# A change to a kernel

A Trainium2 kernel in raw Bass. Each change is traced through the code before it is run; then its result is given, and at the end why.

## The inputs

From the reference program:

~~~python
kernel_name = 'mk_sandwich_d1_jaxref_r8_65a3ac'
~~~

The reference program's inputs, by name, type and shape:

~~~text
L0_attn_x: float32 [8, 512, 128]
L0_attn_Wq: float32 [128, 128]
L0_attn_bq: float32 [128]
L0_attn_Wk: float32 [128, 128]
L0_attn_bk: float32 [128]
L0_attn_Wv: float32 [128, 128]
L0_attn_bv: float32 [128]
L0_attn_Wo: float32 [128, 128]
L0_attn_bo: float32 [128]
L0_attn_attn_scale: float32 [1]
L0_ffn_gate_w: float32 [16, 128]
L0_ffn_gate_b: float32 [16]
L0_ffn_We1: float32 [16, 128, 64]
L0_ffn_be1: float32 [16, 64]
L0_ffn_We2: float32 [16, 64, 128]
L0_ffn_be2: float32 [16, 128]
L0_ffn_We3: float32 [16, 128, 64]
L0_ffn_be3: float32 [16, 64]
L0_ffn_ws1: float32 [128, 128]
L0_ffn_bs1: float32 [128]
L0_ffn_ws2: float32 [128, 128]
L0_ffn_bs2: float32 [128]
L0_ffn_ws3: float32 [128, 128]
L0_ffn_bs3: float32 [128]
~~~

## The kernel

This version passes the check below. Parts that the changes do not touch are left out, as marked.

~~~python
from contextlib import ExitStack
import numpy as np
import concourse.bass as bass
from concourse import mybir
F32 = mybir.dt.float32
F32R = mybir.dt.float32r
BF16 = mybir.dt.bfloat16
ALU = mybir.AluOpType
ACT = mybir.ActivationFunctionType
AX = mybir.AxisListType
P = 128
B, T, C = 8, 512, 128
NT = T // P
CHUNK = 64
H, D = 16, 8
G, HG = 4, 4
E, INTER = 16, 64
NP = 1 + E // 2
EG = 4
VW = 32
# ... lines 21 to 23 left out
ROWS = 3 * HG * D
ROWS_SHIFTED = ROWS + 2 * HG
# ... lines 26 to 35 left out
STAGE = ("xT", "q", "k", "v")
FIRST_USES = [u for u in USES if u not in TAIL]
LAST_USES = [u for u in USES if u not in STAGE]
ROUTED_EARLY = B - 2
LAST = B - 1
GROUP_DMAS = 2 + 2 * HG
def use_number(b, name):
    if b is None:
        return STAGE.index(name)
    after_prologue = len(STAGE)
    after_first = after_prologue + len(FIRST_USES)
    if isinstance(b, int) and b == 0:
        return after_prologue + FIRST_USES.index(name)
    if isinstance(b, int) and b == B - 1:
        return after_first + len(USES) * (B - 2) + LAST_USES.index(name)
    if isinstance(b, int) and b == B:
        return after_first + len(USES) * (B - 2) + len(LAST_USES) + TAIL.index(name)
    return b * len(USES) + (after_first - len(USES) + USES.index(name))
IDENT, MASK, SEL, TRI, REV = 0, P, 2 * P, 2 * P + (NP - 1) * P, 2 * P + (NP - 1) * P + EG * EG
ONES = REV + E
NCONST = ONES + HG
# ... lines 57 to 80 left out
def block_kernel(nc, x, w_attn, cols, w13, w2, b13, gate_w, rows, be2, const, out):
    ctx = ExitStack()
    with ctx:
        def sb(name, shape, dt=F32):
            return ctx.enter_context(nc.sbuf_tensor(name, shape, dt))
        def sem(name):
            return ctx.enter_context(nc.semaphore(name))
        xall = sb("xall", [P, B * NT, C])
        cst = sb("cst", [P, NCONST])
# ... lines 90 to 93 left out
        wa_hi = sb("wa_hi", [P, 4, C], F32R)
        wa_lo = sb("wa_lo", [P, 4, C], F32R)
# ... lines 96 to 110 left out
        km = sb("km", [P, G, HG, T], F32R)
# ... lines 112 to 114 left out
        xnT_hi = sb("xnT_hi", [P, T], F32R)
        xnT_lo = sb("xnT_lo", [P, T], F32R)
        qk_f = sb("qk_f", [P, 2, T])
        qk_split = sb("qk_split", [P, 2, 2, T], F32R)
        vraw = sb("vraw", [P, NT, C])
# ... lines 120 to 129 left out
        xfT_hi = [sb(f"xfT_hi{i}", [P, T], F32R) for i in range(2)]
        xfT_lo = [sb(f"xfT_lo{i}", [P, T], F32R) for i in range(2)]
        xfT_kept = nc.dram_tensor("xfT_kept", [2, P, B * T], F32, kind="Internal").ap()
        xfs_hi = sb("xfs_hi", [P, T], F32R)
        xfs_lo = sb("xfs_lo", [P, T], F32R)
        lmax = sb("lmax", [P, NT])
        after = sb("after", [P, 5, T])
# ... lines 137 to 145 left out
        y_n = ptf[:, 10, :].rearrange("p (t c) -> p t c", t=NT)
        out_sb = ptf[:, 11, :].rearrange("p (t c) -> p t c", t=NT)
        kmf = km[:, :, :, :].rearrange("p g j t -> p (g j) t")
# ... lines 149 to 153 left out
        router_tiles = [xn[:, :, :].rearrange("p t c -> p (t c)"), vraw[:, :, :].rearrange("p t c -> p (t c)"),
                        qk_f[:, 0, :], qk_f[:, 1, :]]
        router_groups = [wa[:, i, :] for i in range(4)]
        rm = [sb(f"rm{i}", [P, B * NT]) for i in range(4)]
        ps_a = [ctx.enter_context(nc.psum_tensor(f"ps_a{i}", [P, 1024], F32)) for i in range(2)]
        ps_b = [ctx.enter_context(nc.psum_tensor(f"ps_b{i}", [P, 512], F32)) for i in range(2)]
        ps_o = ctx.enter_context(nc.psum_tensor("ps_o", [P, 512], F32))
        ps_m = ctx.enter_context(nc.psum_tensor("ps_m", [P, 512], F32))
# ... lines 162 to 167 stand in the diff
        attn_weights, small_hi = sem("attn_weights"), sem("small_hi")
        weights_hi, weights_lo = sem("weights_hi"), sem("weights_lo")
        operands_cleared, ones_placed, half_set = sem("operands_cleared"), sem("ones_placed"), sem("half_set")
        scores_ready, maxes_done = sem("scores_ready"), sem("maxes_done")
# ... lines 172 to 175 left out
        misc_ready, misc_evacuated = sem("misc_ready"), sem("misc_evacuated")
        xT_hi, onT_hi, xfT_hi_done = sem("xT_hi"), sem("onT_hi"), sem("xfT_hi_done")
# ... lines 178 to 183 left out
        qk_lower_done, v_placed = sem("qk_lower_done"), sem("v_placed")
# ... lines 185 to 188 left out
        y_evacuated, yT_ready, y_normed = sem("y_evacuated"), sem("yT_ready"), sem("y_normed")
        router_step, cT_in_psum, cT_ready = sem("router_step"), sem("cT_in_psum"), sem("cT_ready")
        xf_saved, combine_ready, comb_hi, km_zeroed = sem("xf_saved"), sem("combine_ready"), sem("comb_hi"), sem("km_zeroed")
        xf_in = [sem("xf_in0"), sem("xf_in1")]
        wait_carrier = [sem("wait_carrier_dve"), sem("wait_carrier_pool")]
        out_ready, stored = sem("out_ready"), sem("stored")
# ... lines 195 to 197 left out
        def batch_of(b, width):
            return bass.ds(b * width, width) if not isinstance(b, int) else slice(b * width, (b + 1) * width)
        def third(part):
            if part == 0:
                hi, lo = (w[:, :, :].rearrange("p b c -> p (b c)") for w in (w2_hi, w2_lo))
                return hi, lo, w2_raw
            hi, lo = (w[:, part - 1, :, :].rearrange("p b c -> p (b c)") for w in (w13_hi, w13_lo))
            return hi, lo, w13_raw[:, NP * P * (part - 1):NP * P * part]
# ... lines 206 to 208 left out
        def _(sp):
            sp.sem_inc(xf_saved, 1)
            sp.sem_inc(stored, 1)
            sp.dma_start(xall[:, 0:NT, :], x_dram[:, 0:NT, :]).then_inc(x_first, 16)
            sp.dma_start(wa[:, :, :], w_attn).then_inc(wattn_in, 16)
            sp.dma_start(cst[:, :], const).then_inc(const_in, 16)
            sp.dma_start(col[:, 0:5], cols).then_inc(const_in, 16)
            sp.dma_start(row[:, :], rows).then_inc(const_in, 16)
            sp.dma_start(gw[:, :], gate_w).then_inc(const_in, 16)
            sp.dma_start(be[:, :], be2).then_inc(const_in, 16)
            sp.dma_start(b13c[:, :, :], b13).then_inc(const_in, 16)
            sp.dma_start(xall[:, NT:, :], x_dram[:, NT:, :]).then_inc(x_rest, 16)
            sp.dma_start(w2_raw, w2).then_inc(w_in, 16)
# ... lines 222 to 229 stand in the diff
                    sp.wait_ge(st_ready, s * (G * NV) + (NV * (g + 1) - G * NV))
                rows_of = HG * D
                sp.dma_start(qd[0:2 * rows_of, g, :].bitcast(F32),
# ... lines 233 to 238 stand in the diff
                                 qk_split[own, 1, 0, :].bitcast(F32).unsqueeze(1).broadcast_to([D, 2, T])
                                 ).then_inc(kq_in[g], 16)
                    sp.dma_start(km[2 * rows_of + D * j:2 * rows_of + D * (j + 1), g, j, :].bitcast(F32),
                                 qk_split[own, 1, 1, :].bitcast(F32)).then_inc(kq_in[g], 16)
            for g in range(G):
                place_group(0, g)
            def save_xf(b, number):
                sp.wait_ge(misc_evacuated, number + 1)
                sp.dma_start(xfT_kept[0, :, batch_of(b, T)], xfs_hi[:, :].bitcast(F32)).then_inc(xf_saved, 16)
                sp.dma_start(xfT_kept[1, :, batch_of(b, T)], xfs_lo[:, :].bitcast(F32)).then_inc(xf_saved, 16)
            def load_xf(b, parity):
                if not (isinstance(b, int) and b < 2):
                    sp.wait_ge(h3_ready, (b - 1) * NP)
                sp.dma_start(xfT_hi[parity][:, :].bitcast(F32), xfT_kept[0, :, batch_of(b, T)]).then_inc(xf_in[parity], 16)
                sp.dma_start(xfT_lo[parity][:, :].bitcast(F32), xfT_kept[1, :, batch_of(b, T)]).then_inc(xf_in[parity], 16)
            def store_out(b):
                sp.wait_ge(out_ready, b + 1)
                sp.dma_start(out_dram[:, batch_of(b, NT), :], out_sb).then_inc(stored, 16)
            for g in range(G):
                place_group(1, g)
            with sp.Fori(1, B - 1) as b:
                for g in range(G):
                    place_group(b + 1, g)
                save_xf(b - 1, use_number(b, "xfT"))
            sp.wait_ge(xf_saved, 32 * (B - 2) + 1)
            load_xf(0, 0)
            load_xf(1, 1)
            save_xf(B - 2, use_number(LAST, "xfT"))
            load_xf(2, 0)
            save_xf(LAST, use_number(B, "xfT"))
            sp.wait_ge(xf_saved, 32 * B + 1)
            with sp.Fori(0, B // 2 - 2) as i:
# ... lines 271 to 276 left out
            for b in range(B - 3, B):
                store_out(b)
            sp.wait_ge(stored, 16 * B + 1)
        @block.tensor
# ... lines 281 to 288 stand in the diff
                return nc.tensor.matmul(dst, lhs_lo, rhs_hi, start=False, stop=stop)
            def transpose_tiles(number, src):
                claim_misc(number)
                for t in range(NT):
# ... lines 293 to 306 stand in the diff
                n6 = b * (G * NU) + (g * NU + u)
                if not (isinstance(b, int) and b == 0 and g == 0 and u < 2):
                    pe.wait_ge(maxes_done, n6 - 1)
                if u == 0:
                    pe.wait_ge(kq_in[g], b * (16 * GROUP_DMAS) + 16 * GROUP_DMAS)
                width = T - P * t
                pitch = 512 if width > 256 else width
                a = ps_a[u % 2]
                for i, j in enumerate(heads):
                    o = i * pitch
                    nc.tensor.matmul(a[:, o:o + width], qd[0:ROWS, g, P * t:P * t + P], km[0:ROWS, g, j, P * t:T],
                                     start=True, stop=False)
                    last = nc.tensor.matmul(a[:, o:o + P], ident_bf[:, :], mask_bf[:, :], start=False, stop=True)
                last.then_inc(scores_ready, 1)
            def shift_rows(b, g):
# ... lines 322 to 325 left out
                for t in range(NT):
                    last = nc.tensor.transpose(ps_b[0][0:2 * HG, P * t:P * t + P], shift[:, t, :], ident)
                last.then_inc(shift_in_psum, 1)
            def scores_T(b, g, v):
# ... lines 330 to 338 left out
                bank = ps_b[exp_bank(v)]
                for i, j in enumerate(heads):
                    last = nc.tensor.matmul(bank[:, i * width:i * width + width],
                                            km[0:ROWS_SHIFTED, g, j, P * k:P * k + P],
                                            qd[0:ROWS_SHIFTED, g, 0:width], start=True, stop=True)
                last.then_inc(st_ready, 1)
            def values(b, g, k):
# ... lines 346 to 352 left out
                for j in range(HG):
                    last = nc.tensor.matmul(ps_o[32 * j:32 * j + VW, 0:width], vaug[:, k, HG * g + j, :],
                                            pt[:, k, j, T - width:T], start=k == NT - 1, stop=k == 0)
                last.then_inc(pv_done, 1)
            def o_transposes(b, t, number):
# ... lines 358 to 360 left out
                for g in range(G):
                    last = nc.tensor.transpose(ps_m[:, P * g:P * g + P], o_raw[:, g, P * t:P * t + P], ident)
                last.then_inc(misc_ready, 1)
            def logits(b, number):
                claim_misc(number)
                for t in range(NT):
                    hi, lo = xfs_hi[:, P * t:P * t + P], xfs_lo[:, P * t:P * t + P]
                    last = three_pass(ps_m[:, E * t:E * t + E], hi, lo, gw_hi[:, :], gw_lo[:, :])
                last.then_inc(misc_ready, 1)
            def iteration(b, tail, stage):
                def use(name):
                    return use_number(b, name)
                for g in range(G):
# ... lines 374 to 376 left out
                    def scores_ahead(m):
                        if ahead[m]:
                            scores(*ahead[m])
                    scores_ahead(0)
# ... lines 381 to 391 left out
                    scores_ahead(1)
# ... lines 393 to 396 left out
                    scores_ahead(2)
                    if has_before:
                        values(*before, 0)
# ... lines 400 to 414 stand in the diff
                        transpose_tiles(use("onT"), on)
                    if g == 2 and stage:
                        project_tokens(use("v"), 2, xnT_hi, xnT_lo)
                    if g == 3 and tail:
                        pe.wait_ge(xf_ready, b)
                        transpose_tiles(use("xfT"), xf)
# ... lines 421 to 428 stand in the diff
                    values(b, g, 3)
                    if g == 3 and tail:
                        logits(b - 1, use("logits"))
            pe.wait_ge(const_in, 96)
            pe.wait_ge(xn_ready, 1)
            transpose_tiles(use_number(None, "xT"), xn)
            pe.wait_ge(attn_weights, 2)
            project_T(use_number(None, "q"), 0)
# ... lines 437 to 442 stand in the diff
                scores(0, 1, u)
            shift_rows(0, 0)
            iteration(0, tail=False, stage=True)
# ... lines 446 to 448 left out
            def unit(b, p, par, down_prev):
# ... lines 450 to 457 left out
                three_pass(ps_h1[par], w13_hi[:, 0, p, :], w13_lo[:, 0, p, :], xs_hi, xs_lo
# ... lines 459 to 461 left out
                last = three_pass(ps_h3[par], w13_hi[:, 1, p, :], w13_lo[:, 1, p, :], xs_hi, xs_lo)
                if p >= 1:
                    if p == 1:
                        pe.wait_ge(cT_ready, b + 1)
                    last = nc.tensor.matmul(ps_c[par][:, :], sel[:, P * (p - 1):P * p], cT[b_parity(b, par, p)],
                                            start=True, stop=True)
                last.then_inc(h3_ready, 1)
# ... lines 469 to 472 left out
            def down(b, p, par):
# ... lines 474 to 481 left out
                last = three_pass(ps_y[:, :], w2_hi[:, p, :], w2_lo[:, p, :], h_hi[p % 3], h_lo[p % 3],
                                  start=p == 0, stop=p == NP - 1)
                last.then_inc(down_done, 1)
            def y_transposes(b):
                pe.wait_ge(y_evacuated, b + 1)
                pe.wait_ge(cT_ready, min(b + 3, B) if isinstance(b, int) else b + 3)
                for t in range(NT):
                    last = nc.tensor.transpose(ps_m[:, P * t:P * t + P], y_sb[:, P * t:P * t + P], ident)
                last.then_inc(yT_ready, 1)
            def c_transposes(b):
                pe.wait_ge(combine_ready, b + 1)
                for t in range(NT):
                    last = nc.tensor.transpose(ps_m[0:2 * E, P * t:P * t + P], comb[:, t, :], ident)
                last.then_inc(cT_in_psum, 1)
            def rest_of_last(b, p):
                if (b, p) in ((0, 0), (0, 1), (0, 3), (0, 4)):
                    t = ((0, 0), (0, 1), (0, 3), (0, 4)).index((b, p))
                    pe.wait_ge(cT_ready, 1 if t < 2 else 2)
                    o_transposes(LAST, t, use_number(B, f"otr{t}"))
                if (b, p) == (0, 6):
# ... lines 502 to 512 stand in the diff
                        3: use_number(B, "logits")}[b]
            def expert_batch(b, parity):
                for p in range(NP):
                    unit(b, p, (parity + p) % 2, not (isinstance(b, int) and b == 0) or p >= 2)
                    if isinstance(b, int) and b == 0 and p == 0:
                        for k in (2, 1, 0):
                            values(LAST, G - 1, k)
                        claim_misc(last_misc_before_c(0) + 1)
# ... lines 521 to 524 left out
                        rest_of_last(b, p)
                    if p == 2 and not (isinstance(b, int) and b == LAST):
                        if isinstance(b, int):
                            claim_misc(last_misc_before_c(b + 1) + 1)
# ... lines 529 to 535 stand in the diff
            for b in range(3):
                expert_batch(b, b % 2)
            with pe.Fori(0, (B - 4) // 2) as i:
                expert_batch(i * 2 + 3, 1)
                expert_batch(i * 2 + 4, 0)
            expert_batch(LAST, 1)
            down(B - 1, NP - 2, (B - 1 + NP - 2) % 2)
            down(B - 1, NP - 1, (B - 1 + NP - 1) % 2)
            y_transposes(B - 1)
        @block.scalar
        def _(act):
# ... lines 547 to 566 stand in the diff
                nc.scalar.activation(qd[ROWS:ROWS_SHIFTED, g, :], ps_b[0][0:2 * HG, :], ACT.Identity
                                     ).then_inc(shift_placed, 1)
            def exponentials(b, g, v):
                k, heads = EXP_UNITS[v]
# ... lines 571 to 576 left out
                nc.scalar.activation(pt[:, k, heads[0]:heads[0] + len(heads), T - width:T], src, ACT.Exp
                                     ).then_inc(exps_done, 1)
            def evacuate_o(b, g):
                act.wait_ge(pv_done, (b * G + g) * NT + NT)
                nc.scalar.activation(o_raw[:, g, :], ps_o[:, :], ACT.Identity).then_inc(o_evacuated, 1)
            def gate_exponentials(first, after_last, number):
                act.wait_ge(misc_evacuated, number + 1)
                ge = gexp[:, first:after_last, :, :].rearrange("p b t e -> p (b t e)")
                nc.scalar.activation(ge, ge, ACT.Exp).then_inc(gate_exp, 1)
            def split_experts(part):
                if part == 0:
                    act.wait_ge(w_in, 32)
                    for dst, src in ((gw_hi, gw), (be_hi, be)):
                        nc.scalar.activation(dst[:, :], src[:, :], ACT.Identity).then_inc(weights_hi, 1)
                    nc.scalar.activation(sel[:, :], cst[0:2 * E, SEL:TRI], ACT.Identity).then_inc(weights_hi, 1)
                dst, _, src = third(part)
                nc.scalar.activation(dst, src, ACT.Identity).then_inc(weights_hi, 1)
            def iteration(b, tail, stage):
                def use(name):
                    return use_number(b, name)
# ... lines 597 to 626 left out
            nc.scalar.activation(wa_hi[:, :, :], wa[:, :, :], ACT.Identity).then_inc(attn_weights, 1)
            act.wait_ge(const_in, 96)
            nc.scalar.activation(ident_bf[:, :], cst[:, IDENT:IDENT + P], ACT.Identity).then_inc(small_hi, 1)
            nc.scalar.activation(mask_bf[:, :], cst[:, MASK:MASK + P], ACT.Identity).then_inc(small_hi, 1)
            nc.scalar.activation(col[:, 5:6], col[:, 0:1], ACT.Identity, scale=col[:, 4:5]).then_inc(small_hi, 1)
            split_hi(use_number(None, "xT"), xnT_hi[:, :], 0.0, xT_hi)
            act.wait_ge(small_hi, 3)
            read_qk(0, use_number(None, "q"), 0)
            read_qk(0, use_number(None, "k"), 1)
            read_v(0, use_number(None, "v"))
# ... lines 637 to 641 left out
            def silu_tile(b, p, par):
# ... lines 643 to 646 left out
                nc.scalar.activation(silu[p % 3], ps_h1[par], ACT.Silu, bias=b13c[:, 0, p:p + 1]).then_inc(silu_done, 1)
            def hidden_hi(b, p):
# ... lines 649 to 652 left out
                nc.scalar.activation(h_hi[p % 3], hbuf[p % 3], ACT.Identity).then_inc(h_hi_done, 1)
            def evacuate_y(b):
                act.wait_ge(down_done, b * NP + NP)
                nc.scalar.activation(y_sb, ps_y[:, :], ACT.Identity, bias=col[:, 3:4]).then_inc(y_evacuated, 1)
            def evacuate_c(b, parity):
                if not (isinstance(b, int) and b < 2):
                    act.wait_ge(down_done, (b - 1) * NP)
                act.wait_ge(cT_in_psum, b + 1)
                nc.scalar.activation(cT[parity], ps_m[0:2 * E, :], ACT.Identity).then_inc(cT_ready, 1)
# ... lines 662 to 671 stand in the diff
                    if isinstance(b, int) and b < 3:
                        rest_of_last(b, p)
                    if p == 2 and not (isinstance(b, int) and b == 0):
                        evacuate_y(b - 1)
                    if p == 3 and not (isinstance(b, int) and b == LAST):
# ... lines 677 to 682 left out
            evacuate_o(LAST, G - 1)
# ... lines 684 to 689 left out
            expert_batch(LAST, 1)
# ... lines 691 to 693 left out
        def _(dve):
            def norm_stats(i, count, tiles):
# ... lines 696 to 699 left out
                for t in range(NT):
                    last = nc.vector.bn_aggr(mv[:, i, t, :], bst[:, i, t, :])
                last.then_inc(moments[i], 1)
            def normalise(i, count, tiles, dst, done):
                dve.wait_ge(rstds[i], count + 1)
                for t in range(NT):
                    last = nc.vector.tensor_scalar(dst[:, t, :], tiles(t), mv[:, i, t, 0:1], rstd[:, i, t:t + 1],
                                                   ALU.subtract, ALU.mult)
                last.then_inc(done, 1)
# ... lines 709 to 712 left out
            def split_lo(dst, hi, hi_done, count, bias=0.0):
                dve.wait_ge(hi_done, count + 1)
                nc.vector.scalar_tensor_tensor(dst, ps_m[:, :], bias, hi.bitcast(F32), ALU.add, ALU.subtract
                                               ).then_inc(misc_evacuated, 1)
# ... lines 717 to 727 left out
            def normalise_o(b, t, number):
                dve.wait_ge(misc_ready, number + 1)
# ... lines 730 to 732 left out
                nc.vector.tensor_tensor(on[:, t, :].rearrange("p (h d) -> p h d", d=D), heads[:, :, 0:D],
                                        rsum[:, t, :].unsqueeze(2).broadcast_to([P, H, D]), ALU.mult
                                        ).then_inc(misc_evacuated, 1)
            def add_bo(number):
                dve.wait_ge(misc_ready, number + 1)
                nc.vector.tensor_tensor(att[:, :, :], ps_m[:, :].rearrange("p (t c) -> p t c", t=NT),
                                        row[:, 0:C].unsqueeze(1).broadcast_to([P, NT, C]), ALU.add
                                        ).then_inc(misc_evacuated, 1)
            def shift_logits(b, number):
                dve.wait_ge(misc_ready, number + 1)
# ... lines 743 to 745 left out
                nc.vector.tensor_tensor(gexp[:, batch_of(b, 1), :, :].rearrange("p a t e -> p (a t) e"), lg, lmax[:, :].unsqueeze(2).broadcast_to([P, NT, E]),
                                        ALU.subtract).then_inc(misc_evacuated, 1)
            def split_experts(part):
                dve.wait_ge(weights_hi, 4 + part)
# ... lines 750 to 754 left out
                nc.vector.tensor_tensor(lo, src, hi.bitcast(F32), ALU.subtract).then_inc(weights_lo, 1)
# ... lines 756 to 762 left out
            def route(part, first, after_last):
# ... lines 764 to 766 left out
                s, pairs, a, b_ = (r[:, 0:n * E].rearrange("p (t e) -> p t e", e=E) for r in router_tiles)
# ... lines 768 to 781 left out
                if part == "softmax":
                    dve.wait_ge(gate_exp, 1 if first == 0 else 2)
# ... lines 784 to 830 left out
            def early_route(g, m):
                if (g, m) == (1, 0):
                    dve.wait_ge(v_placed, B * G)
                    dve.wait_ge(qk_lower_done, 2 * B)
                    dve.wait_ge(xn_ready, B)
                    dve.wait_ge(attn_weights, 2)
                    route("softmax", 0, ROUTED_EARLY)
                for place, part in (((1, 3), "pairs"), ((2, 2), "group sums"), ((2, 4), "ranks"),
                                    ((2, 5), "group mask"), ((3, 1), "first"), ((3, 3), "second"), ((3, 4), "weights")):
                    if (g, m) == place:
                        route(part, 0, ROUTED_EARLY)
                if (g, m) == (3, 4):
                    combine(0)
            def iteration(b, tail, stage, stage_norm):
                def use(name):
                    return use_number(b, name)
                for g in range(G):
                    for m in range(NU):
                        if units_ahead(b, g, stage, m):
                            maxima(*units_ahead(b, g, stage, m))
                        if m == 0:
                            if g == 1 and stage_norm:
# ... lines 853 to 858 left out
                        if m == 1:
                            if g == 0 and stage:
                                split_lo(xnT_lo[:, :], xnT_hi[:, :], xT_hi, b + 1)
                            if g == 2 and tail:
                                dve.wait_ge(misc_evacuated, use("oproj") + 1)
                                norm_stats(1, b - 1, tile_in(att))
# ... lines 865 to 871 stand in the diff
                                normalise(2, b - 1, x_tile(b - 1), xf, xf_ready)
                        if m == 3:
                            if g == 0 and tail:
                                normalise_o(b - 1, 0, use("otr0"))
                            if g == 2 and tail:
                                normalise(1, b - 1, tile_in(att), attn_n, attn_normed)
                        if m == 4 and g == 0 and tail:
                            normalise_o(b - 1, 1, use("otr1"))
                        if m == 5:
                            if g == 0 and tail:
                                normalise_o(b - 1, 2, use("otr2"))
                            if g == 1 and tail:
                                split_lo(oT_lo[:, :], oT_hi[:, :], onT_hi, b - 1, col[:, 2:3])
                            if g == 3 and tail:
                                split_lo(xfs_lo[:, :], xfs_hi[:, :], xfT_hi_done, b - 1)
# ... lines 887 to 893 left out
            norm_stats(0, 0, x_tile(0))
            dve.wait_ge(attn_weights, 1)
            nc.vector.tensor_tensor(wa_lo[:, :, :], wa[:, :, :], wa_hi[:, :, :].bitcast(F32), ALU.subtract
# ... lines 897 to 902 stand in the diff
            for u in range(NU):
                maxima(0, 0, u)
            for u in range(NU // 2):
                maxima(0, 1, u)
            iteration(0, tail=False, stage=True, stage_norm=True)
            with dve.Fori(1, B - 2) as b:
                iteration(b, tail=True, stage=True, stage_norm=True)
            iteration(B - 2, tail=True, stage=True, stage_norm=False)
            iteration(B - 1, tail=True, stage=False, stage_norm=False)
            def hidden(b, p, par):
# ... lines 913 to 917 left out
                if p == 0:
                    nc.vector.scalar_tensor_tensor(hbuf[0], ps_h3[par], b13c[:, 1, 0:1], silu[0], ALU.add, ALU.mult
                                                   ).then_inc(h_done, 1)
                    return
                nc.vector.scalar_tensor_tensor(gated[p % 3], ps_h3[par], b13c[:, 1, p:p + 1], silu[p % 3],
                                               ALU.add, ALU.mult).then_inc(gated_done, 1)
                dve.wait_ge(gated_done, b * (NP - 1) + p)
                nc.vector.tensor_tensor(hbuf[p % 3], ps_c[par][:, :], gated[p % 3], ALU.mult).then_inc(h_done, 1)
            def y_tiles(t):
                return ps_m[:, P * t:P * t + P]
            def rest_of_last(b, p):
                if (b, p) in ((0, 0), (0, 1), (0, 3), (0, 4)):
                    t = ((0, 0), (0, 1), (0, 3), (0, 4)).index((b, p))
                    normalise_o(LAST, t, use_number(B, f"otr{t}"))
                if (b, p) == (0, 6):
                    split_lo(oT_lo[:, :], oT_hi[:, :], onT_hi, LAST, col[:, 2:3])
                if (b, p) == (0, 8):
                    add_bo(use_number(B, "oproj"))
# ... lines 936 to 957 stand in the diff
                    if p == 1 and not (isinstance(b, int) and b == LAST):
# ... lines 959 to 969 stand in the diff
                expert_batch(i * 2 + 3, 1)
                expert_batch(i * 2 + 4, 0)
            expert_batch(LAST, 1)
# ... lines 973 to 978 stand in the diff
                pool.sem_inc(wait_carrier[1], 1)
            def inverse_deviation(i, count):
                pool.wait_ge(moments[i], count + 1)
                carry_wait()
                nc.gpsimd.tensor_scalar(ve[:, i, :], mv[:, i, :, 1], EPS, 1.0, ALU.add, ALU.mult
                                        ).then_inc(eps_added[i], 1)
                pool.wait_ge(eps_added[i], count + 1)
                nc.gpsimd.tensor_tensor(rstd[:, i, :], ve[:, i, :], halfneg[:, :], ALU.pow).then_inc(rstds[i], 1)
                pool.wait_ge(rstds[i], count + 1)
            def qk_lower(s, number, which):
                pool.wait_ge(misc_evacuated, number + 1)
                nc.gpsimd.tensor_tensor(qk_split[:, which, 1, :], qk_f[:, which, :],
                                        qk_split[:, which, 0, :].bitcast(F32), ALU.subtract).then_inc(qk_lower_done, 1)
                pool.wait_ge(qk_lower_done, s * 2 + (which + 1))
            def place_v(s, g, number):
                pool.wait_ge(misc_evacuated, number + 1)
# ... lines 995 to 997 left out
                nc.gpsimd.tensor_scalar(vaug[:, :, HG * g:HG * (g + 1), 0:D],
                                        vraw[:, :, D * HG * g:D * HG * (g + 1)].rearrange("p t (h d) -> p t h d", d=D),
                                        1.0, 1.0, ALU.mult, ALU.mult).then_inc(v_placed, 1)
                pool.wait_ge(v_placed, s * G + (g + 1))
            def mask_exponentials(b, g, upper):
# ... lines 1003 to 1006 left out
                d = T - P
                for part in range(2):
                    v = pt[CHUNK * part:CHUNK * (part + 1), k, :, d + CHUNK * part:d + CHUNK * (part + 1)]
                    nc.gpsimd.affine_select(out=v, in_=v, compare_op=ALU.is_ge, fill=0.0, base=0,
                                            pattern=[[0, 2], [0, HG], [1, CHUNK]], channel_multiplier=-1
                                            ).then_inc(masks_done, 1)
                    pool.wait_ge(masks_done, n * 6 + ((0 if upper else 3) + part + 1))
                    carry_wait()
                nc.gpsimd.memset(pt[0:CHUNK, k, :, d + CHUNK:T], 0.0).then_inc(masks_done, 1)
                pool.wait_ge(masks_done, n * 6 + (3 if upper else 6))
            def split_shift(b, g):
# ... lines 1018 to 1026 left out
                nc.gpsimd.tensor_tensor(shift[:, :, HG:2 * HG].bitcast(F32R), src, shift[:, :, 0:HG], ALU.subtract
                                        ).then_inc(shift_split, 1)
                pool.wait_ge(shift_split, n + 1)
            def add_x(b):
                pool.wait_ge(attn_normed, b + 1)
                v = xall[:, batch_of(b, NT), :]
                nc.gpsimd.tensor_tensor(v, v, attn_n[:, :, :], ALU.add).then_inc(x2_ready, 1)
                pool.wait_ge(x2_ready, b + 1)
            def iteration(b, tail, stage, v_number, stage_norm):
                def use(name):
                    return use_number(b, name)
                for g in range(G):
                    if tail or g:
                        mask_exponentials(*((b, g - 1) if g else (b - 1, G - 1)), False)
                    if g == 1 and stage:
                        qk_lower(b + 1, use("q"), 0)
                    if g == 3 and tail:
                        inverse_deviation(2, b - 1)
# ... lines 1045 to 1048 left out
                    if g == 1:
                        if stage:
                            qk_lower(b + 1, use("k"), 1)
                        if stage_norm:
                            inverse_deviation(0, b + 2)
                    if g == 2 and tail:
                        inverse_deviation(1, b - 1)
                    mask_exponentials(b, g, True)
                    if g == 2 and tail:
                        add_x(b - 1)
                    if g == 3 and stage:
                        for gg in range(G - 1):
# ... lines 1061 to 1082 stand in the diff
            with pool.Fori(2, B - 2) as b:
                iteration(b, True, True, use_number(b, "v") - len(USES), True)
            iteration(B - 2, True, True, use_number(B - 3, "v"), False)
            iteration(B - 1, True, False, use_number(B - 2, "v"), False)
            mask_exponentials(B - 1, G - 1, False)
            def hidden_lower(b, p):
                q = b * NP + p
# ... lines 1090 to 1118 stand in the diff
    from concourse.bass_utils import run_bass_kernel_spmd
    a = {k: np.asarray(v) for k, v in inputs.items()}
    at, ff = (lambda n: a["L0_attn_" + n]), (lambda n: a["L0_ffn_" + n])
    def pairs_in(w):
# ... lines 1123 to 1125 left out
    w_attn = np.stack([at("Wq").T, at("Wk").T, at("Wv").T, at("Wo").T], axis=1)
    cols = np.stack([at("bq"), at("bk"), at("bv"), ff("bs2"),
                     np.broadcast_to(at("attn_scale"), (C,))], axis=1)
    w13 = np.stack([up_weights(ff("ws1"), ff("We1")), up_weights(ff("ws3"), ff("We3"))], axis=1).reshape(C, -1)
    w2 = np.concatenate([ff("ws2")[None], ff("We2").reshape(E // 2, P, C)], axis=0).transpose(1, 0, 2).reshape(P, -1)
    b13 = np.stack([np.concatenate([ff("bs1")[None], ff("be1").reshape(E // 2, P)], axis=0).T,
                    np.concatenate([ff("bs3")[None], ff("be3").reshape(E // 2, P)], axis=0).T], axis=1)
    rows = np.broadcast_to(np.concatenate([at("bo"), ff("gate_b")])[None, :], (P, C + E))
    arrays = {
        "x": a["L0_attn_x"].reshape(B * T, C), "w_attn": w_attn, "cols": cols, "w13": w13, "w2": w2, "b13": b13,
        "gate_w": ff("gate_w").T, "rows": rows, "be2": np.concatenate([ff("be2"), ff("be2")], axis=0),
# ... lines 1137 to 1142 left out
    args.append(nc.dram_tensor("out_0", (B * T, C), F32, kind="ExternalOutput").ap())
# ... lines 1144 to 1146 left out
~~~

## The check

Each version is built for the chip and then run in the instruction-level simulator with its race detector on. The run must end, and the outputs must be finite and agree with the reference within bounds. A version can fail by a data race, a semaphore race, a deadlock, NaN or inf, wrong values, a read of memory that it has not written, or a refusal by the build. The simulator fills memory that was never written with NaN and refuses most reads of bytes that still belong to an earlier tile.

## Change 1, to the kernel above

~~~diff
--- before.py
+++ after.py
@@ -162,6 +162,7 @@
         ps_h1 = [ps_a[0][:, 512 * i:512 * i + 512] for i in range(2)]
         ps_h3 = [ps_a[1][:, 512 * i:512 * i + 512] for i in range(2)]
         ps_c = ps_b
+        first_banks = [ps_m[:, :], ps_a[0][:, 0:512], ps_a[1][:, 0:512], ps_o[:, :]]
         ps_y = ps_o
         x_first, x_rest = sem("x_first"), sem("x_rest")
         const_in, wattn_in, w_in = sem("const_in"), sem("wattn_in"), sem("w_in")
@@ -222,8 +223,7 @@
             sp.dma_start(w13_raw, w13).then_inc(w_in, 16)
             def place_group(s, g):
                 if isinstance(s, int) and s == 0:
-                    sp.wait_ge(qk_lower_done, 2)
-                    sp.wait_ge(operands_cleared, 1)
+                    sp.wait_ge(qk_lower_done, 1)
                 else:
                     if g == 0:
                         sp.wait_ge(qk_lower_done, s * 2 + 2)
@@ -233,6 +233,9 @@
                              qk_split[rows_of * g:rows_of * (g + 1), 0, :, :].bitcast(F32)).then_inc(kq_in[g], 16)
                 sp.dma_start(qd[2 * rows_of:ROWS, g, :].bitcast(F32),
                              qk_split[rows_of * g:rows_of * (g + 1), 0, 0, :].bitcast(F32)).then_inc(kq_in[g], 16)
+                if isinstance(s, int) and s == 0:
+                    sp.wait_ge(qk_lower_done, 2)
+                    sp.wait_ge(operands_cleared, g + 1)
                 for j in range(HG):
                     own = slice(rows_of * g + D * j, rows_of * g + D * (j + 1))
                     sp.dma_start(km[2 * D * j:2 * D * (j + 1), g, j, :].bitcast(F32),
@@ -281,8 +284,10 @@
         def _(pe):
             ident = cst[:, IDENT:IDENT + P]
             def claim_misc(number):
-                if not (isinstance(number, int) and number == 0):
-                    pe.wait_ge(misc_evacuated, number)
+                if isinstance(number, int) and number < len(STAGE):
+                    return first_banks[number]
+                pe.wait_ge(misc_evacuated, number)
+                return ps_m[:, :]
             def three_pass(dst, lhs_hi, lhs_lo, rhs_hi, rhs_lo, start=True, stop=True):
                 nc.tensor.matmul(dst, lhs_hi, rhs_hi, start=start, stop=False)
                 nc.tensor.matmul(dst, lhs_hi, rhs_lo, start=False, stop=False)
@@ -293,14 +298,14 @@
                     last = nc.tensor.transpose(ps_m[:, P * t:P * t + P], src[:, t, :], ident)
                 last.then_inc(misc_ready, 1)
             def project_T(number, which):
-                claim_misc(number)
-                three_pass(ps_m[:, :], wa_hi[:, which, :], wa_lo[:, which, :], xnT_hi[:, :], xnT_lo[:, :]
+                bank = claim_misc(number)
+                three_pass(bank, wa_hi[:, which, :], wa_lo[:, which, :], xnT_hi[:, :], xnT_lo[:, :]
                            ).then_inc(misc_ready, 1)
             def project_tokens(number, which, src_hi, src_lo):
-                claim_misc(number)
+                bank = claim_misc(number)
                 for t in range(NT):
                     s = slice(P * t, P * t + P)
-                    last = three_pass(ps_m[:, s], src_hi[:, s], src_lo[:, s], wa_hi[:, which, :], wa_lo[:, which, :])
+                    last = three_pass(bank[:, s], src_hi[:, s], src_lo[:, s], wa_hi[:, which, :], wa_lo[:, which, :])
                 last.then_inc(misc_ready, 1)
             def scores(b, g, u):
                 t, heads = MAX_UNITS[u]
@@ -400,15 +405,15 @@
                     if g == 1 and tail:
                         o_transposes(b - 1, 3, use("otr3"))
                     scores_T(b, g, 4)
+                    scores_ahead(3)
                     scores_T(b, g, 5)
-                    scores_ahead(3)
                     if g == 0 and tail:
                         o_transposes(b - 1, 0, use("otr0"))
                     if g == 1 and stage:
                         project_T(use("k"), 1)
                     scores_T(b, g, 6)
+                    scores_ahead(4)
                     scores_T(b, g, 7)
-                    scores_ahead(4)
                     if g == 0 and tail:
                         o_transposes(b - 1, 1, use("otr1"))
                     if g == 1 and tail:
@@ -421,8 +426,8 @@
                     if follower(b, g, stage):
                         shift_rows(*follower(b, g, stage))
                     scores_T(b, g, 8)
+                    scores_ahead(5)
                     scores_T(b, g, 9)
-                    scores_ahead(5)
                     if g == 0 and tail:
                         o_transposes(b - 1, 2, use("otr2"))
                     scores_T(b, g, 10)
@@ -437,6 +442,7 @@
             project_T(use_number(None, "k"), 1)
             project_tokens(use_number(None, "v"), 2, xnT_hi, xnT_lo)
             pe.wait_ge(small_hi, 3)
+            pe.wait_ge(misc_evacuated, len(STAGE))
             for u in range(NU):
                 scores(0, 0, u)
             for u in range(NU // 2):
@@ -502,11 +508,11 @@
                     transpose_tiles(use_number(B, "onT"), on)
                 if (b, p) == (0, 8):
                     project_tokens(use_number(B, "oproj"), 3, oT_hi, oT_lo)
-                if (b, p) == (1, 8):
+                if (b, p) == (1, 7):
                     pe.wait_ge(y_normed, 1)
                     pe.wait_ge(xf_ready, B)
                     transpose_tiles(use_number(B, "xfT"), xf)
-                if (b, p) == (2, 1):
+                if (b, p) == (1, 8):
                     logits(LAST, use_number(B, "logits"))
             def last_misc_before_c(b):
                 return {0: use_number(LAST, "logits"), 1: use_number(B, "otr1"), 2: use_number(B, "oproj"),
@@ -529,7 +535,7 @@
                         else:
                             pe.wait_ge(y_normed, b - 1)
                         c_transposes(b + 1)
-                    if p == 4 and not (isinstance(b, int) and b == 0):
+                    if p == 3 and not (isinstance(b, int) and b == 0):
                         y_transposes(b - 1)
             pe.wait_ge(maxes_done, B * G * NU)
             pe.wait_ge(weights_lo, 5)
@@ -547,20 +553,22 @@
             def split_hi(number, dst, bias, done):
                 act.wait_ge(misc_ready, number + 1)
                 nc.scalar.activation(dst, ps_m[:, :], ACT.Identity, bias=bias).then_inc(done, 1)
+            def bank_of(number):
+                return first_banks[number] if isinstance(number, int) and number < len(STAGE) else ps_m[:, :]
             def read_qk(s, number, which):
                 if which == 0 and not (isinstance(s, int) and s == 0):
                     for g in range(G):
                         act.wait_ge(kq_in[g], s * (16 * GROUP_DMAS))
                 act.wait_ge(misc_ready, number + 1)
                 scale, bias = (col[:, 4:5], col[:, 5:6]) if which == 0 else (1.0, col[:, 1:2])
-                nc.scalar.activation(qk_split[:, which, 0, :], ps_m[:, :], ACT.Identity, bias=bias, scale=scale)
-                nc.scalar.activation(qk_f[:, which, :], ps_m[:, :], ACT.Identity, bias=bias, scale=scale
+                nc.scalar.activation(qk_split[:, which, 0, :], bank_of(number), ACT.Identity, bias=bias, scale=scale)
+                nc.scalar.activation(qk_f[:, which, :], bank_of(number), ACT.Identity, bias=bias, scale=scale
                                      ).then_inc(misc_evacuated, 1)
             def read_v(s, number):
                 if not (isinstance(s, int) and s == 0):
                     act.wait_ge(v_placed, s * G)
                 act.wait_ge(misc_ready, number + 1)
-                nc.scalar.activation(vraw[:, :, :].rearrange("p t c -> p (t c)"), ps_m[:, :], ACT.Identity
+                nc.scalar.activation(vraw[:, :, :].rearrange("p t c -> p (t c)"), bank_of(number), ACT.Identity
                                      ).then_inc(misc_evacuated, 1)
             def place_shift(b, g):
                 act.wait_ge(shift_in_psum, b * G + (g + 1))
@@ -662,10 +670,10 @@
             def rest_of_last(b, p):
                 if (b, p) == (0, 7):
                     split_hi(use_number(B, "onT"), oT_hi[:, :], col[:, 2:3], onT_hi)
-                if (b, p) == (2, 0):
+                if (b, p) == (1, 8):
                     act.wait_ge(xf_saved, LAST * 32 + 1)
                     split_hi(use_number(B, "xfT"), xfs_hi[:, :], 0.0, xfT_hi_done)
-                if (b, p) == (2, 3):
+                if (b, p) == (2, 1):
                     gate_exponentials(ROUTED_EARLY, B, use_number(B, "logits"))
             def expert_batch(b, parity):
                 for p in range(NP):
@@ -865,7 +873,7 @@
                         if m == 2:
                             if g == 1 and tail:
                                 normalise_o(b - 1, 3, use("otr3"))
-                            if g == 1 and stage_norm:
+                            if g == 2 and stage_norm:
                                 dve.wait_ge(misc_ready, use("xT") + 1)
                                 normalise(0, b + 2, x_tile(b + 2), xn, xn_ready)
                             if g == 3 and tail:
@@ -897,6 +905,10 @@
                                     ).then_inc(attn_weights, 1)
             normalise(0, 0, x_tile(0), xn, xn_ready)
             split_lo(xnT_lo[:, :], xnT_hi[:, :], xT_hi, 0)
+            for which, name in enumerate(("q", "k")):
+                dve.wait_ge(misc_evacuated, use_number(None, name) + 1)
+                nc.vector.tensor_tensor(qk_split[:, which, 1, :], qk_f[:, which, :],
+                                        qk_split[:, which, 0, :].bitcast(F32), ALU.subtract).then_inc(qk_lower_done, 1)
             dve.wait_ge(x_rest, 16)
             norm_stats(0, 1, x_tile(1))
             normalise(0, 1, x_tile(1), xn, xn_ready)
@@ -936,22 +948,25 @@
                 if (b, p) == (1, 0):
                     dve.wait_ge(misc_evacuated, use_number(B, "oproj") + 1)
                     norm_stats(1, LAST, tile_in(att))
-                if (b, p) == (1, 2):
+                if (b, p) == (1, 1):
                     normalise(1, LAST, tile_in(att), attn_n, attn_normed)
-                if (b, p) == (1, 4):
+                if (b, p) == (1, 3):
                     dve.wait_ge(x2_ready, B)
                     norm_stats(2, LAST, x_tile(LAST))
-                if (b, p) == (1, 6):
+                if (b, p) == (1, 5):
                     normalise(2, LAST, x_tile(LAST), xf, xf_ready)
+                if (b, p) == (1, 7):
+                    split_lo(xfs_lo[:, :], xfs_hi[:, :], xfT_hi_done, LAST)
                 if (b, p) == (1, 8):
-                    split_lo(xfs_lo[:, :], xfs_hi[:, :], xfT_hi_done, LAST)
-                if (b, p) == (2, 1):
                     shift_logits(LAST, use_number(B, "logits"))
-                for place, parts in ((3, ("softmax",)), (4, ("pairs",)), (5, ("group sums",)), (6, ("ranks",)),
-                                     (7, ("group mask",)), (8, ("first", "second", "weights"))):
-                    if (b, p) == (2, place):
-                        for part in parts:
-                            route(part, ROUTED_EARLY, B)
+                for place, part in enumerate(("softmax", "pairs", "group sums", "ranks", "group mask", "first",
+                                              "second", "weights")):
+                    if (b, p) == (2, place + 1):
+                        route(part, ROUTED_EARLY, B)
+            def finish(b):
+                dve.wait_ge(y_normed, b + 1)
+                dve.wait_ge(stored, b * 16 + 1)
+                nc.vector.tensor_tensor(out_sb, y_n, xall[:, batch_of(b, NT), :], ALU.add).then_inc(out_ready, 1)
             def expert_batch(b, parity):
                 for p in range(NP):
                     hidden(b, p, (parity + p) % 2)
@@ -959,11 +974,13 @@
                         combine(b + 1)
                     if isinstance(b, int) and b < 3:
                         rest_of_last(b, p)
-                    if p == 5 and not (isinstance(b, int) and b == 0):
+                    if p == 4 and not (isinstance(b, int) and b == 0):
                         dve.wait_ge(yT_ready, b)
                         norm_stats(3, b - 1, y_tiles)
+                    if p == 6 and not (isinstance(b, int) and b == 0):
+                        normalise(3, b - 1, y_tiles, y_n, y_normed)
                     if p == 7 and not (isinstance(b, int) and b == 0):
-                        normalise(3, b - 1, y_tiles, y_n, y_normed)
+                        finish(b - 1)
             for b in range(3):
                 expert_batch(b, b % 2)
             with dve.Fori(0, (B - 4) // 2) as i:
@@ -973,6 +990,7 @@
             dve.wait_ge(yT_ready, B)
             norm_stats(3, B - 1, y_tiles)
             normalise(3, B - 1, y_tiles, y_n, y_normed)
+            finish(B - 1)
         @block.gpsimd
         def _(pool):
             def carry_wait():
@@ -1061,22 +1079,25 @@
                             place_v(b + 1, gg, use("v"))
             pool.wait_ge(half_set, 1)
             inverse_deviation(0, 0)
-            nc.gpsimd.memset(km[:, :, :, :].rearrange("p g j t -> p (g j t)").bitcast(F32), 0.0).then_inc(km_zeroed, 1)
+            pool.wait_ge(const_in, 96)
+            def clear_operand(g):
+                nc.gpsimd.memset(km[:, g, :, :].rearrange("p j t -> p (j t)").bitcast(F32), 0.0).then_inc(km_zeroed, 1)
+                pool.wait_ge(km_zeroed, g + 1)
+                nc.gpsimd.tensor_scalar(km[ROWS:ROWS_SHIFTED, g, :, :],
+                                        cst[ROWS:ROWS_SHIFTED, ONES:ONES + HG].unsqueeze(2).broadcast_to(
+                                            [ROWS_SHIFTED - ROWS, HG, T]), 1.0, 1.0, ALU.mult, ALU.mult
+                                        ).then_inc(operands_cleared, 1)
+                pool.wait_ge(operands_cleared, g + 1)
+            clear_operand(0)
+            clear_operand(1)
             nc.gpsimd.memset(vaug[:, :, :, D + 1:VW], 0.0).then_inc(ones_placed, 1)
             nc.gpsimd.memset(vaug[:, :, :, D:D + 1], 1.0).then_inc(ones_placed, 1)
-            pool.wait_ge(km_zeroed, 1)
             pool.wait_ge(ones_placed, 2)
-            pool.wait_ge(const_in, 96)
-            nc.gpsimd.tensor_scalar(km[ROWS:ROWS_SHIFTED, :, :, :],
-                                    cst[ROWS:ROWS_SHIFTED, ONES:ONES + HG].unsqueeze(1).unsqueeze(3).broadcast_to(
-                                        [ROWS_SHIFTED - ROWS, G, HG, T]), 1.0, 1.0, ALU.mult, ALU.mult
-                                    ).then_inc(operands_cleared, 1)
-            pool.wait_ge(operands_cleared, 1)
-            qk_lower(0, use_number(None, "q"), 0)
-            qk_lower(0, use_number(None, "k"), 1)
+            inverse_deviation(0, 1)
+            for g in range(2, G):
+                clear_operand(g)
             for g in range(G - 1):
                 place_v(0, g, use_number(None, "v"))
-            inverse_deviation(0, 1)
             split_shift(0, 0)
             iteration(0, False, True, use_number(None, "v"), True)
             iteration(1, True, True, use_number(0, "v"), True)
@@ -1090,29 +1111,22 @@
                 pool.wait_ge(h_hi_done, q + 1)
                 nc.gpsimd.tensor_tensor(h_lo[p % 3], hbuf[p % 3], h_hi[p % 3].bitcast(F32), ALU.subtract
                                         ).then_inc(h_split, 1)
-            def finish(b):
-                pool.wait_ge(y_normed, b + 1)
-                pool.wait_ge(stored, b * 16 + 1)
-                nc.gpsimd.tensor_tensor(out_sb, y_n, xall[:, batch_of(b, NT), :], ALU.add).then_inc(out_ready, 1)
             def expert_batch(b):
                 for p in range(NP):
                     hidden_lower(b, p)
-                    if p == 5 and not (isinstance(b, int) and b == 0):
+                    if p == 4 and not (isinstance(b, int) and b == 0):
                         inverse_deviation(3, b - 1)
-                    if p == 8 and not (isinstance(b, int) and b == 0):
-                        finish(b - 1)
                     if isinstance(b, int) and (b, p) == (1, 0):
                         inverse_deviation(1, LAST)
-                    if isinstance(b, int) and (b, p) == (1, 2):
+                    if isinstance(b, int) and (b, p) == (1, 1):
                         add_x(LAST)
-                    if isinstance(b, int) and (b, p) == (1, 4):
+                    if isinstance(b, int) and (b, p) == (1, 3):
                         inverse_deviation(2, LAST)
             expert_batch(0)
             expert_batch(1)
             with pool.Fori(2, B) as b:
                 expert_batch(b)
             inverse_deviation(3, B - 1)
-            finish(B - 1)
 _OUT = ((B, T, C), "float32")
 def kernel(**inputs):
     import concourse.bacc as bacc
~~~

### Trace

1. The diff's hunks, in order.
- 162: `first_banks` names `ps_m`, `ps_a[0][:, 0:512]`, `ps_a[1][:, 0:512]` and `ps_o` for misc uses 0 to 3.
- 222/233: `place_group(0, g)` waits `qk_lower_done` 1 before the `qd` DMAs, then `qk_lower_done` 2 and `operands_cleared` g+1 before the `km` DMAs.
- 281/293: `claim_misc` returns a bank, with no wait for integer numbers below 4; the projections write that bank.
- 400/421: `scores_ahead(3..5)` move one `scores_T` earlier.
- 437: PE waits `misc_evacuated` 4 before the first `scores`.
- 502/529: PE's last-batch transposes, logits and `y_transposes` move earlier.
- 547/662: ACT reads `bank_of(number)`; the last-batch split and gate exponentials move.
- 865/897: DVE's `normalise(0, b+2)` moves to g==2; DVE takes the prologue lower splits into `qk_split`.
- 936/959/973: DVE's places move, and `finish` moves to DVE.
- 1061/1090: Pool clears `km` per group, loses `qk_lower(0, ...)` and `finish`, and moves `inverse_deviation`.

2. Prologue numbers. `use_number(None, name)` is `STAGE.index(name)`: xT=0, q=1, k=2, v=3. All are Python ints below `len(STAGE)` = 4, so each takes the first return of `claim_misc`. In a Fori, numbers are not ints, and b=0 numbers begin at 4; those wait and use `ps_m`. The bank choice on ACT in `bank_of` uses the same test, so writer and reader agree on the bank: q in `ps_a[0]`, k in `ps_a[1]`, v in `ps_o`. Each is 512 fp32, one bank.

3. What did the removed wait cover? Old `claim_misc(1)` was `pe.wait_ge(misc_evacuated, 1)`. The first increment of `misc_evacuated` is in DVE's `split_lo(xnT_lo[:, :], xnT_hi[:, :], xT_hi, 0)`, which itself waits `xT_hi` >= 1, raised by ACT's `split_hi(use_number(None, "xT"), xnT_hi[:, :], 0.0, xT_hi)`. So value 1 meant two things: `ps_m` was free, and both halves of `xnT` were written. Moving q to another bank meets only the first meaning.

4. Does another wait give PE the operands? The PE stream at the start is `pe.wait_ge(const_in, 96)`, `pe.wait_ge(xn_ready, 1)`, `transpose_tiles(0, xn)` ending in `misc_ready` 1, `pe.wait_ge(attn_weights, 2)`, then `project_T(1, 0)`. The body of `project_T` is now `bank = claim_misc(number)` and `three_pass(bank, wa_hi..., wa_lo..., xnT_hi[:, :], xnT_lo[:, :])`. `three_pass` issues its matmuls with no wait. The only candidate is `attn_weights` 2.

5. Who raises `attn_weights`? ACT's copy into `wa_hi` gives 1. DVE, after `dve.wait_ge(attn_weights, 1)`, writes `wa_lo` and gives 2. On DVE this is followed by `normalise(0, 0, ..., xn_ready)` and only then `split_lo`. So 2 is reached before `xn_ready` is, and is already met when PE comes to it. It says nothing about `xnT_hi` or `xnT_lo`.

6. The schedule with values. PE finishes the four transposes and raises `misc_ready` to 1. ACT's `split_hi` waits `misc_ready` >= 1, then reads `ps_m` and writes `xnT_hi`, `xT_hi` = 1. DVE then writes `xnT_lo`, `misc_evacuated` = 1. Meanwhile PE has nothing left to wait for and issues `matmul(ps_a[0][:, 0:512], wa_hi, xnT_hi)`. The read of `xnT_hi` by PE and the write by ACT have no edge in either direction; so too `xnT_lo` between PE and DVE. The architecture page of the Trainium skill states that engines run in parallel and synchronize only through semaphores, so no order can be inferred between these queues. The suspicion stays open to the end: no line closes it.

7. Do k and v repeat it? `project_T(2, 1)` and `project_tokens(3, 2, xnT_hi, xnT_lo)` also take the early return, so no wait comes until `pe.wait_ge(small_hi, 3)` and the added `pe.wait_ge(misc_evacuated, len(STAGE))`. Both stand after the three projections. That added wait does protect `ps_a` from `scores(0, 0, u)`, since 4 needs all of xT, q, k and v evacuated.

8. Semaphore side effect. `misc_evacuated` was raised by DVE first and then by ACT in a chain. Now ACT's q evacuation needs only `misc_ready` 2, which PE can raise before DVE's `split_lo`. DVE's new `dve.wait_ge(misc_evacuated, 2)` stands after its own `split_lo`, but the ACT q and k increments no longer depend on that increment. Possible trouble, and it comes later than the first matmul.

9. Operand placement. For s=0 the `qd` DMAs read `qk_split[..., 0, :, :]`, upper and lower parts of q. DVE's first loop trip waits `misc_evacuated` 2, writes `qk_split[:, 0, 1, :]` and raises `qk_lower_done` 1: intended order covers it. The k reads wait 2. For group g, `operands_cleared` g+1 follows `clear_operand(g)`, in which `km_zeroed` g+1 orders the memset before the ones rows. Pool waits each, so the counts are 1 to 4 and match.

10. Moved `finish`. It reads `y_n` after `y_normed` b+1, and writes `out_sb` after `stored` 16b+1, starting from SP's `sp.sem_inc(stored, 1)`. SP's `store_out(b)` waits `out_ready` b+1. On DVE `finish(b-1)` at p==7 follows `normalise(3, ...)` at p==6; for the tail it follows line 992's normalise. The counts close.

11. Last-batch moves. `y_transposes(0)` at (1, 3) fills `ps_m`; DVE reads it at p==4 and p==6; PE's transpose at (1, 7) waits `y_normed` 1. `logits(LAST)` at (1, 8) claims after the `xfT` evacuation. The loop bodies of ACT around p are partly left out, so the full absence of a cycle there cannot be shown; no cycle is visible.

12. Weighing. The unordered prologue read in steps 4 to 6 happens on every schedule, right after the first transposes, before any moved code is reached. PE would in practice find `xnT_hi` unwritten and thus NaN-filled, so NaN or an unwritten-read report is the rival name for the same fault. The cause is two accesses to `xnT_hi` and `xnT_lo` that nothing orders, so the forecast is a data race.

Verdict before the run: it fails with a data race (chance of passing: 4 in 100).

### Result

The version read memory that it had not written, or went out of bounds.

~~~text
RuntimeError: Attempt to read data for sbuf tensor xnT_hi (id: 33) accessed memory that's uninitialized
~~~

## Trying a fix

Steps 3 to 6 found this: the uninitialized `xnT_hi` of the message is the moving operand of the prologue's q projection, left without `misc_evacuated` 1. One PE wait before q restores both halves; k and v follow in the same queue, and the separate banks stay.

~~~diff
--- before.py
+++ after.py
@@ -439,4 +439,5 @@
             transpose_tiles(use_number(None, "xT"), xn)
             pe.wait_ge(attn_weights, 2)
+            pe.wait_ge(misc_evacuated, 1)
             project_T(use_number(None, "q"), 0)
             project_T(use_number(None, "k"), 1)
~~~

Count 1 can come only from DVE's `split_lo`, itself behind ACT's `split_hi`, so both operands are written before the first matmul. The increments for q, k and v then follow that wait through `misc_ready`, which also settles step 8. No cycle arises, since neither producer needs q. The remaining risk is a hidden fault in the moved last-batch steps, whose surroundings are partly left out; their printed waits look consistent. Chance of passing: 85 in 100.

The patched version passed the check.

The run confirms the repair; the patched version was not run on a chip. The patch cures the fault and keeps the separate banks. It orders one matmul more than its operands need: of `xnT`, the first matmul of `three_pass` reads only `xnT_hi`, and a wait on `xT_hi` would suffice there, with `misc_evacuated` 1 needed only before the matmul on `xnT_lo`. The moved last-batch steps passed along with it, but no run tested them alone.

## Why change 1 failed

The deciding rule comes from the Trainium skill's architecture page: engines synchronize only through semaphores. In the passing kernel, `claim_misc(1)` protected these reads, because its one wait meant both that `ps_m` was free and that `xnT` was written. A separate bank replaces only the first meaning. The failing version was not run on a chip; there the projections could use stale SBUF bytes.

The trace in hindsight. Steps 3 to 6 found the cause; step 12 went wrong in naming the result. It wrote that the PE "would in practice find `xnT_hi` unwritten", called that a rival name, and still forecast a data race because no edge orders the accesses.

The code pointed to the unwritten read. `split_hi` starts with `act.wait_ge(misc_ready, number + 1)`, which the last transpose satisfies. The PE's next instruction after that transpose, apart from the already met `attn_weights` wait, is the matmul. ACT's activation stands behind the `misc_ready` wait, and that activation is the first write of `xnT_hi`.

Step 8 left a second doubt open: ACT's q evacuation could raise `misc_evacuated` before `split_lo` does. The patched version removes it, since q's matmul there follows `split_lo`'s increment. Step 11 rightly says that left-out lines keep it from ruling out a cycle.

To carry over. When a wait is dropped, for instance because a buffer gets its own bank, trace who raises that semaphore and which operands its value also guaranteed. Where the reader runs before the first write of its operand starts, an unwritten read is a likelier forecast than a race.
